# A change to a kernel

A Trainium2 kernel in raw Bass. Each change is traced through the code before it is run; then its result is given, and at the end why.

## The inputs

The reference program's inputs, by name, type and shape:

~~~text
x: float32 [4, 512, 256]
ctx_768: float32 [4, 64, 192]
L0_xattn_pre_w1: float32 [192, 256]
L0_xattn_pre_w2: float32 [256, 256]
L0_xattn_norm_w: float32 [4, 256]
L0_xattn_in_proj_w: float32 [4, 1024, 256]
L0_xattn_conv_w: float32 [4, 512, 4]
L0_xattn_conv_b: float32 [4, 512]
L0_xattn_x_proj_w: float32 [4, 48, 512]
L0_xattn_dt_proj_w: float32 [4, 512, 16]
L0_xattn_dt_proj_b: float32 [4, 512]
L0_xattn_A_log: float32 [4, 512, 16]
L0_xattn_D_param: float32 [4, 512]
L0_xattn_out_proj_w: float32 [4, 256, 512]
L0_xattn_final_norm_w: float32 [256]
L1_xattn_ln1_w: float32 [256]
L1_xattn_ln1_b: float32 [256]
L1_xattn_ln2_w: float32 [192]
L1_xattn_ln2_b: float32 [192]
L1_xattn_ln3_w: float32 [256]
L1_xattn_ln3_b: float32 [256]
L1_xattn_Wq: float32 [256, 256]
L1_xattn_Wkv: float32 [192, 512]
L1_xattn_Wproj: float32 [256, 256]
L1_xattn_bproj: float32 [256]
L1_xattn_W1: float32 [256, 1024]
L1_xattn_b1: float32 [1024]
L1_xattn_W2: float32 [1024, 256]
L1_xattn_b2: float32 [256]
~~~

## The kernel

This version passes the check below. Parts that the changes do not touch are left out, as marked.

~~~python
from contextlib import ExitStack
import concourse.bass as bass
from concourse import mybir
F32 = mybir.dt.float32
BF16 = mybir.dt.bfloat16
U32 = mybir.dt.uint32
ALU = mybir.AluOpType
ACT = mybir.ActivationFunctionType
AX_X = mybir.AxisListType.X
P = 128
B = 4
S = 512
PRE = 64
T = PRE + S
HALF = T // 2
D = 256
KD = D // P
DC = 192
KC = 2
PC = DC // KC
DI = 2 * D
ET = DI // P
NS = 16
R = D // 16
NX = R + 2 * NS
TAPS = 4
L = 4
UNITS = L * B
W = ET * T
BANK = 512
EPS = 1e-5
SMALL = 2.0 ** -6
HEADS = 16
HD = D // HEADS
GH = 8
# ... lines 36 to 39 left out
def mamba_xattn_kernel(nc, xT, ctxT, pre_w1, pre_w2, norm_w, in_w, conv_w, conv_b, x_w, dt_w, dt_b,
                       a_log, d_skip, out_w, fin_w, ln1, ln2, ln3, wq, wkv, wproj, bproj, w1, b1, w2, b2,
                       outT):
    with ExitStack() as top:
        def sb(name, shape, dt=F32, ctx=top):
            return ctx.enter_context(nc.sbuf_tensor(name, shape, dt))
        def sem(name):
            return top.enter_context(nc.semaphore(name))
        h = sb("h", [P, KD, B, T])
        ones = sb("ones", [P, P])
        ident = sb("ident", [P, P])
        mamba_layers(nc, top, h, ones, ident, xT, ctxT, pre_w1, pre_w2, norm_w, in_w, conv_w, conv_b,
                     x_w, dt_w, dt_b, a_log, d_skip, out_w)
        attention_block(nc, top, h, ones, ident, ctxT, fin_w, ln1, ln2, ln3, wq, wkv, wproj, bproj,
                        w1, b1, w2, b2, outT)
def mamba_layers(nc, top, h, ones, ident, xT, ctxT, pre_w1, pre_w2, norm_w, in_w, conv_w, conv_b,
                 x_w, dt_w, dt_b, a_log, d_skip, out_w):
    with ExitStack() as ctx:
        def sb(name, shape, dt=F32):
            return ctx.enter_context(nc.sbuf_tensor(name, shape, dt))
        def psum(name, shape):
            return ctx.enter_context(nc.psum_tensor(name, shape, F32))
        def sem(name):
            return top.enter_context(nc.semaphore(name))
        w_in = sb("w_in", [P, KD, 2 * DI])
        w_out = sb("w_out", [P, ET, D])
        w_x = sb("w_x", [P, ET, NX])
        w_dt = sb("w_dt", [NX, DI])
        NPA = ET * TAPS + ET + ET + KD
        par_all = sb("par_all", [P, L, NPA])
        par = sb("par", [P, NPA])
        dskip = sb("dskip", [P, L, ET])
        nega_all = sb("nega_all", [P, L, ET * NS])
        nega = sb("nega", [P, ET * NS])
        cw = lambda et, k: par[:, et * TAPS + k:et * TAPS + k + 1]
        cb = lambda et: par[:, ET * TAPS + et:ET * TAPS + et + 1]
        dtb = lambda et: par[:, ET * TAPS + ET + et:ET * TAPS + ET + et + 1]
        nw = lambda kd: par[:, ET * TAPS + 2 * ET + kd:ET * TAPS + 2 * ET + kd + 1]
        xc = [sb(f"xc{p}", [P, ET, T]) for p in range(2)]
        sz = [sb(f"sz{p}", [P, ET, T]) for p in range(2)]
# ... lines 80 to 90 stand in the diff
        xdbl = sb("xdbl", [NX, T])
        rest = sb("rest", [2 * NS, T])
        pick = sb("pick", [3 * 2 * NS, 2 * NS], BF16)
        dA = [sb(f"dA{p}", [P, ET, T]) for p in range(2)]
        st = [sb(f"st{p}", [P, ET, T]) for p in range(SLOTS)]
        Bs = [sb(f"Bs{p}", [P, T]) for p in range(2)]
        Cs = [sb(f"Cs{p}", [P, T]) for p in range(SLOTS)]
# ... lines 98 to 101 left out
        cT = flat1[0:PC, 0:KC * B * PRE].rearrange("p (k t) -> p k t", k=KC)
        p1 = flat1[:, 512:512 + KD * B * PRE].rearrange("p (k t) -> p k t", k=KD)
        y_ps = psum("y_ps", [P, 5 * BANK])
        bc_ps = psum("bc_ps", [P, 2, BANK])
        pj_ps = psum("pj_ps", [P, BANK])
        x_in = sem("x_in")
        pre_in = sem("pre_in")
        par_in = sem("par_in")
        wA_in = sem("wA_in")
        wO_in = sem("wO_in")
        consts = sem("consts")
        zeroed = sem("zeroed")
# ... lines 114 to 120 left out
        squares = sem("squares")
        ss_mm = sem("ss_mm")
        ln_ms = sem("ln_ms")
        rstd_ok = sem("rstd_ok")
        xn_ok = sem("xn_ok")
        xi_mm = sem("xi_mm")
        xraw_ok = sem("xraw_ok")
        conv_op = sem("conv_op")
        z_mm = sem("z_mm")
        z_copied = sem("z_copied")
        sz_ok = sem("sz_ok")
        xc_ok = sem("xc_ok")
        xp_mm = sem("xp_mm")
        xdbl_ok = sem("xdbl_ok")
        part_op = sem("part_op")
        dt_mm = sem("dt_mm")
        dtx_ok = sem("dtx_ok")
        sp_act = sem("sp_act")
        sp_op = sem("sp_op")
        ser_op = sem("ser_op")
        u_ok = sem("u_ok")
        bc_mm = sem("bc_mm")
        b_ok = sem("b_ok")
        c_ok = sem("c_ok")
        dA_ok = sem("dA_ok")
        dbu_ok = sem("dbu_ok")
        scanned = sem("scanned")
# ... lines 148 to 163 stand in the diff
                unit(2 * j + 1, 1, True)
                unit(2 * j + 2, 0, True)
            unit(UNITS - 1, (UNITS - 1) % 2, False)
        block = ctx.enter_context(nc.Block())
        @block.sync
        def _(sp):
# ... lines 170 to 173 left out
            for src, n in ((conv_w, ET * TAPS), (conv_b, ET), (dt_b, ET), (norm_w, KD)):
                sp.dma_start(par_all[:, :, o:o + n], src.rearrange("p (l e) -> p l e", l=L)).then_inc(par_in, 16)
                o += n
            sp.dma_start(h[:, 0, :, PRE:T], xT[0:P].rearrange("p (b t) -> p b t", b=B)).then_inc(x_in, 16)
            sp.dma_start(h[:, 1, :, PRE:T], xT[P:D].rearrange("p (b t) -> p b t", b=B)).then_inc(x_in, 16)
            def load_a(l):
                sp.dma_start(w_in[:], in_w[l].rearrange("(k p) e -> p k e", p=P)).then_inc(wA_in, 16)
                sp.dma_start(w_x[:], x_w[l].rearrange("(k p) e -> p k e", p=P)).then_inc(wA_in, 16)
                sp.dma_start(w_dt[2 * NS:NX, :], dt_w[l]).then_inc(wA_in, 16)
            def load_o(l):
                sp.dma_start(w_out[:], out_w[l].rearrange("(k p) e -> p k e", p=P)).then_inc(wO_in, 16)
            load_a(0)
            sp.dma_start(nega_all[:], a_log.rearrange("p (l e) -> p l e", l=L)).then_inc(par_in, 16)
            sp.dma_start(dskip[:], d_skip.rearrange("p (l e) -> p l e", l=L)).then_inc(par_in, 16)
            load_o(0)
            with sp.Fori(1, L) as l:
                sp.wait_ge(dt_mm, 2 * ET * B * l)
                sp.wait_ge(z_mm, 2 * ET * B * l)
                load_a(l)
                sp.wait_ge(op_mm, 2 * KD * B * l)
                load_o(l)
        @block.gpsimd
        def _(pool):
            nc.gpsimd.memset(ident[:], 0.0).then_inc(consts, 1)
            nc.gpsimd.memset(pick[:], 0.0).then_inc(consts, 1)
            pool.wait_ge(consts, 2)
            nc.gpsimd.affine_select(out=ident[:], in_=ident[:], compare_op=ALU.not_equal, fill=1.0, base=0,
                                    pattern=[[-1, P]], channel_multiplier=1).then_inc(consts, 1)
            for q in range(3):
                part = pick[2 * NS * q:2 * NS * (q + 1), :]
# ... lines 204 to 281 stand in the diff
                        pe.wait_ge(part_op, PART * (i + 1))
                    if not (isinstance(i, int) and i == 0 and n == 0):
                        pe.wait_ge(c_ok, NS * i + n)
                else:
                    pe.wait_ge(b_ok, NS * i + n + 1)
                row = which * NS + n
                for half in range(2):
                    mm = nc.tensor.matmul(bc_ps[:, half, 0:HALF], pick[:, row:row + 1].broadcast_to([96, P]),
                                          bcs[p][:, hs(half)], start=True, stop=True)
                mm.then_inc(bc_mm, 1)
            def state_sum(i, n, cs):
                if n == 0 and 0 in cs:
                    if not (isinstance(i, int) and i == 0):
                        pe.wait_ge(y_out, i)
                if 0 in cs:
                    pe.wait_ge(c_mul, NS * i + n + 1)
                s = st[n % SLOTS][:].rearrange("p e t -> p (e t)")
                for c in cs:
                    lo, hi = c * BANK, min(W, (c + 1) * BANK)
# ... lines 301 to 319 stand in the diff
                    old = (i, n - LAG) if n >= LAG else (i - 1, n - LAG + NS)
                    have = n >= LAG or not (isinstance(i, int) and i == 0)
                    if go:
                        spread(*nxt, 0)
                    todo[0]()
                    if go:
                        spread(*nxt, 1)
                    if have:
                        state_sum(*old, (0, 1, 2))
                    todo[1]()
                    if have:
                        state_sum(*old, (3, 4))
                    todo[2]()
            pe.wait_ge(pre_in, 48)
            for m in range(KD):
                for k in range(KC):
                    mm = nc.tensor.matmul(y_ps[:, m * BANK:m * BANK + B * PRE], pw1[:, k, m * P:m * P + P],
                                          cT[:, k, :], start=k == 0, stop=k == KC - 1)
                mm.then_inc(pre_mm, 1)
            pe.wait_ge(pre_act, KD)
            for m in range(KD):
                for k in range(KD):
                    mm = nc.tensor.matmul(y_ps[:, (2 + m) * BANK:(2 + m) * BANK + B * PRE],
# ... lines 343 to 399 stand in the diff
                if not (isinstance(k, int) and k == 0):
                    act.wait_ge(sp_op, 2 * k)
                nc.scalar.activation(sq, h[:, :, bsel, :], ACT.Square).then_inc(squares, 1)
            def finish_rstd(k):
                act.wait_ge(ln_ms, 2 * k + 2)
                nc.scalar.activation(rstd[:], rstd[:], ACT.Exp, scale=-0.5).then_inc(rstd_ok, 1)
            def silus(k, p):
# ... lines 407 to 419 stand in the diff
                act.wait_ge(sp_act, SP_ACT * k + 3 * g + 2)
                nc.scalar.activation(dt[p][:, e, :], wexp[:, e, :], ACT.Ln, bias=1.0).then_inc(sp_act, 1)
            def decay(i, p, n, ets):
                if 0 in ets:
                    if n == 0:
                        act.wait_ge(sp_op, 2 * (i + 1))
                        if not (isinstance(i, int) and i == 0):
                            act.wait_ge(dA_ok, NS * i)
                        layer = i // B
                        nc.scalar.activation(nega[:], nega_all[:, layer, :], ACT.Copy).then_inc(nega_cur, 1)
                        act.wait_ge(nega_cur, i + 1)
                    if not (isinstance(i, int) and i == 0 and n < 2):
                        act.wait_ge(scanned, NS * i + n - 1)
                for et in ets:
                    a = nc.scalar.activation(dA[n % 2][:, et, 1:T], dt[p][:, et, 1:T], ACT.Exp,
                                             scale=nega[:, et * NS + n:et * NS + n + 1])
                if ET - 1 in ets:
                    a.then_inc(dA_ok, 1)
            def take_row(i, n, which):
                act.wait_ge(bc_mm, 2 * (NS * i + n) + which + 1)
                if which == 0:
                    if not (isinstance(i, int) and i == 0 and n < 2):
                        act.wait_ge(dbu_ok, NS * i + n - 1)
                    dst, ok = Bs[n % 2], b_ok
                else:
                    if not (isinstance(i, int) and i == 0 and n < SLOTS):
                        act.wait_ge(c_mul, NS * i + n - SLOTS + 1)
# ... lines 447 to 474 stand in the diff
                        take_row(nxt[0], nxt[2], 1)
                        decay(*nxt, (1, 2))
                    todo[1]()
                    if go:
                        decay(*nxt, (3,))
                    todo[2]()
                    if ahead:
                        after_step(i + 1, q, n)
            for m in range(KD):
                act.wait_ge(pre_mm, m + 1)
                nc.scalar.activation(p1[:, m, :], y_ps[:, m * BANK:m * BANK + B * PRE],
                                     ACT.Silu).then_inc(pre_act, 1)
            nc.scalar.preload_act_table_set(LN_EXP)
            act.wait_ge(par_in, 96)
# ... lines 489 to 505 stand in the diff
                if not (isinstance(k, int) and k == 0):
                    dve.wait_ge(dtx_ok, 2 * ET * k)
                nc.vector.tensor_copy(par[:], par_all[:, k // B, :]).then_inc(par_cur, 1)
                dve.wait_ge(par_cur, k + 1)
            def norm(k):
                dve.wait_ge(rstd_ok, k + 1)
                for kd in range(KD):
                    a = nc.vector.scalar_tensor_tensor(out=xn[:, kd, :], in0=h[:, kd, k % B, :], scalar=nw(kd),
                                                       in1=rstd[:], op0=ALU.mult, op1=ALU.mult)
# ... lines 515 to 530 stand in the diff
                dve.wait_ge(xdbl_ok, 2 * k + 2)
                if not (isinstance(k, int) and k < 2):
                    dve.wait_ge(c_ok, NS * (k - 1))
                part = [bcs[p][n * j:n * j + n, :] for j in range(3)]
                src = xdbl[0:n, :]
                for j in range(3):
                    nc.vector.tensor_copy(part[j], src).then_inc(part_op, 1)
                    dve.wait_ge(part_op, PART * k + 2 * j + 1)
                    if j < 2:
# ... lines 540 to 580 stand in the diff
                for n in range(NS):
                    s = n % SLOTS
                    dve.wait_ge(b_ok, NS * i + n + 1)
                    if n == 0:
                        dve.wait_ge(u_ok, 2 * (i + 1))
                    if not (first and n < SLOTS):
                        dve.wait_ge(y_mm, NS * i + n - SLOTS + 1)
                    nc.vector.tensor_tensor(st[s][:], u[p][:], Bs[n % 2][:].unsqueeze(1).broadcast_to([P, ET, T]),
                                            ALU.mult).then_inc(dbu_ok, 1)
# ... lines 590 to 620 stand in the diff
                                      y_ps[:, (2 + m) * BANK:(2 + m) * BANK + B * PRE].rearrange(
                                          "p (b t) -> p b t", b=B)).then_inc(h_pre, 1)
            dve.wait_ge(a_exp, 1)
            nc.vector.tensor_scalar(nega_all[:], nega_all[:], -1.0, None, ALU.mult).then_inc(a_neg, 1)
            dve.wait_ge(par_in, 96)
            dve.wait_ge(x_in, 32)
            copy_params(0)
            norm(0)
# ... lines 629 to 640 stand in the diff
        def sb(name, shape, dt=F32):
            return ctx.enter_context(nc.sbuf_tensor(name, shape, dt))
        def psum(name, shape):
            return ctx.enter_context(nc.psum_tensor(name, shape, F32))
        def sem(name):
            return top.enter_context(nc.semaphore(name))
        CT = B * PRE
# ... lines 648 to 664 left out
        eps = sb("eps_l1", [P, 1])
# ... lines 666 to 670 left out
        vdup = sb("vdup", [P, B, D])
# ... lines 672 to 674 left out
        sq = sb("sq_l1", [P, KD, S])
# ... lines 676 to 678 left out
        xn = sb("xn_l1", [P, KD, S])
# ... lines 680 to 690 left out
        w_in = sem("l1_w_in")
        c_in = sem("l1_c_in")
        consts = sem("l1_consts")
        zeroed = sem("l1_zeroed")
# ... lines 695 to 714 left out
        xn_ok = sem("l1_xn_ok")
# ... lines 716 to 721 left out
        NAMES = [u for u, _ in USES]
        N_USES = len(USES) - 1
        N_ACT = sum(e == "act" for _, e in USES)
        N_DVE = sum(e == "dve" for _, e in USES)
# ... lines 726 to 728 left out
        def taken(b, use):
            at = NAMES.index(use)
            who = USES[at][1]
            n = sum(e == who for _, e in USES[:at + 1])
            return (by_act, N_ACT * b + n) if who == "act" else (by_dve, N_DVE * b + n)
        def before(use):
            at = NAMES.index(use) - 2
            ago = 0 if at >= 0 else 1
            at %= len(USES)
            if USES[at][1] is None:
                at -= 2
            return NAMES[at], ago
# ... lines 741 to 744 left out
        def _(sp):
# ... lines 746 to 748 left out
            for t, src in ((fin_s, fin_w), (ln1_s, ln1), (ln3_s, ln3), (bp_s, bproj), (b1_s, b1), (b2_s, b2)):
                sp.dma_start(t[:], src).then_inc(w_in, 16)
            for t, src in ((wq_s, wq), (wp_s, wproj), (w1_s, w1), (w2_s, w2)):
                sp.dma_start(t[:], src.rearrange("(k p) e -> p k e", p=P)).then_inc(w_in, 16)
            with sp.Fori(0, B) as b:
                for kd in range(KD):
                    sp.wait_ge(*taken(b, f"y{kd}"))
                    sp.dma_start(outT[kd, b], res[:, kd, :]).then_inc(stored, 16)
            sp.wait_ge(stored, 16 * KD * B)
        @block.gpsimd
        def _(pool):
# ... lines 760 to 768 left out
            pool.wait_ge(kv_out, G + 2 * B)
            vd = vdup[:].rearrange("p b (g j two c) -> p b g j two c", g=G, j=PG, two=2)
            vb = vblk[:].rearrange("p g (j c) -> p g j c", c=160)
            with pool.Fori(0, B) as b:
                pool.wait_ge(sc_mm, QT * b)
                for g in range(G):
                    k = nc.gpsimd.tensor_tensor(
                        kblk[:, g], kT[:, g, bass.ts(b, PRE)].unsqueeze(1).broadcast_to([P, GH, PRE]), kmask[:],
                        ALU.mult)
# ... lines 778 to 780 left out
                for odd in range(2):
                    if odd:
                        pool.wait_ge(vblk_ok, 2 * b + 1)
                    rows = slice(PRE * odd, PRE * odd + PRE)
# ... lines 785 to 790 left out
        def _(pe):
            def begin(b, use):
                prev, ago = before(use)
                if not (ago and isinstance(b, int) and b == 0):
                    pe.wait_ge(*taken(b - ago, prev))
            def project(b, use, pairs, cols=S):
                begin(b, use)
                for n, (lhsT, rhs) in enumerate(pairs):
                    mm = nc.tensor.matmul(bank(use)[:, 0:cols], lhsT, rhs, start=n == 0, stop=n == len(pairs) - 1)
                mm.then_inc(pj_mm, 1)
            pe.wait_ge(c_in, 48)
            pe.wait_ge(zeroed, 2)
            for k in range(KC):
                mm = nc.tensor.matmul(pj[0][:, 0:CT], ones_c[:], cT[:, k, :], start=k == 0, stop=k == KC - 1)
            mm.then_inc(c_mm, 1)
            pe.wait_ge(c_act, 1)
            for k in range(KC):
                mm = nc.tensor.matmul(pj[1][:, 0:CT], ones_c[:], cq[:, k, :], start=k == 0, stop=k == KC - 1)
            mm.then_inc(c_mm, 1)
            pe.wait_ge(c_act, 5)
            for g in range(G):
                for k in range(KC):
                    mm = nc.tensor.matmul(pj[g][:, 0:CT], wkv_s[:, k, g * P:g * P + P], cT[:, k, :],
                                          start=k == 0, stop=k == KC - 1)
                mm.then_inc(c_mm, 1)
            for b in range(B):
                for odd in range(2):
                    for k in range(KC):
                        mm = nc.tensor.matmul(sc[b % 2][:].rearrange("p h k -> p (h k)")[
# ... lines 820 to 822 left out
                    mm.then_inc(c_mm, 1)
            pe.wait_ge(kv_out, G + 2 * B)
            pe.wait_ge(w_in, 160)
            def mean_of(t):
                return [(ones[:], t[:, k, :]) for k in range(KD)]
            def scores(b, t):
                if not (isinstance(b, int) and b == 0 and t < 2):
                    pe.wait_ge(shifted, QT * b + t - 1)
                for g in range(G):
                    mm = nc.tensor.matmul(sc[t % 2][:, g * GH:(g + 1) * GH, :].rearrange("p h k -> p (h k)"),
                                          qT[:, g, t * P:t * P + P], kblk[:, g].rearrange("p h k -> p (h k)"),
                                          start=True, stop=True)
                mm.then_inc(sc_mm, 1)
            def turn(b, t):
# ... lines 837 to 839 left out
                for j in range(PAIRS):
                    mm = nc.tensor.transpose(tp[:, j, :], e[:, j, :], ident[:])
                mm.then_inc(tp_mm, 1)
            def sequence(b):
# ... lines 844 to 849 left out
                pe.wait_ge(xn_ok, 2 * b + 1)
# ... lines 851 to 870 left out
                pe.wait_ge(xn_ok, 2 * b + 2)
# ... lines 872 to 880 left out
        def _(act):
            def rstd(b, use, nth):
                act.wait_ge(pj_mm, filled(b, use))
                act.wait_ge(xh_ok, 3 * b + nth)
                nc.scalar.activation(rs[:], bank(use)[:], ACT.Ln, bias=eps[:, 0:1]).then_inc(by_act, 1)
                act.wait_ge(*taken(b, use))
                nc.scalar.activation(rs[:], rs[:], ACT.Exp, scale=-0.5).then_inc(rs_ok, 1)
            def shift(b, nth, ln):
                act.wait_ge(xh_ok, 3 * b + nth)
                for k in range(KD):
                    a = nc.scalar.activation(xn[:, k, :], xm[:, k, :], ACT.Identity,
                                             bias=ln[:, KD + k:KD + k + 1])
                a.then_inc(xn_ok, 1)
# ... lines 894 to 897 left out
            nc.scalar.activation(crs[:], pj[1][0:PC, 0:CT], ACT.Ln, bias=eps[0:PC, 0:1]).then_inc(c_act, 1)
# ... lines 899 to 901 left out
            for k in range(KC):
                nc.scalar.activation(cT[:, k, :], cT[:, k, :], ACT.Identity,
                                     bias=ln2_s[:, KC + k:KC + k + 1]).then_inc(c_act, 1)
            for g in range(G):
                act.wait_ge(c_mm, 3 + g)
                nc.scalar.activation(kT[:, g, :], pj[g][:, 0:CT], ACT.Copy).then_inc(kv_out, 1)
            for b in range(B):
                for odd in range(2):
                    act.wait_ge(c_mm, 2 + G + 2 * b + odd + 1)
                    rows = slice(odd * PRE, odd * PRE + PRE)
                    nc.scalar.activation(vdup[rows, b, :], sc[b % 2][:].rearrange("p h k -> p (h k)")[
                        rows, b // 2 * BANK:b // 2 * BANK + D], ACT.Copy).then_inc(kv_out, 1)
            act.wait_ge(w_in, 160)
            def sequence(b):
# ... lines 916 to 937 left out
                for m in range(KH):
                    act.wait_ge(pj_mm, filled(b, f"h{m}"))
                    nc.scalar.activation(hT[:, m, :], bank(f"h{m}")[:], ACT.Gelu,
                                         bias=b1_s[:, m:m + 1]).then_inc(by_act, 1)
# ... lines 942 to 949 left out
        def _(dve):
# ... lines 951 to 1054 left out
~~~

## The check

Each version is built for the chip and then run in the instruction-level simulator with its race detector on. The run must end, and the outputs must be finite and agree with the reference within bounds. A version can fail by a data race, a semaphore race, a deadlock, NaN or inf, wrong values, a read of memory that it has not written, or a refusal by the build. The simulator fills memory that was never written with NaN and refuses most reads of bytes that still belong to an earlier tile.

## Change 1, to the kernel above

~~~diff
--- before.py
+++ after.py
@@ -80,11 +80,11 @@
         dt = [sb(f"dt{p}", [P, ET, T]) for p in range(2)]
         u = [sb(f"u{p}", [P, ET, T]) for p in range(2)]
         bcs = [sb(f"bcs{p}", [3 * 2 * NS, T], BF16) for p in range(2)]
-        xraw = sb("xraw", [P, 2, TAPS - 1 + T])
         wexp = sb("wexp", [P, ET, T])
         ser = sb("ser", [P, ET, T])
         xn = wexp[:, 0:KD, :]
         sq = ser[:, 0:KD, :]
+        xraw = [wexp[:, 2, :], wexp[:, 3, :], ser[:, 2, :], ser[:, 3, :]]
         rstd = sb("rstd", [P, T])
         eps = sb("eps", [P, 1])
         carrier = sb("carrier", [P, 1])
@@ -148,16 +148,30 @@
         c_mul = sem("c_mul")
         y_mm = sem("y_mm")
         y_out = sem("y_out")
+        y_skip = sem("y_skip")
         gated = sem("gated")
         op_mm = sem("op_mm")
+        op_out = sem("op_out")
         res_ok = sem("res_ok")
         SP_ACT, SER, PART = 6, 10, 5
-        PLAN = ((0, "ss", (0, 1)), (3, "op", (0, 1, 2)), (4, "op", (3,)), (4, "xi", (0, 1)),
-                (5, "xi", (2, 3, 4)), (6, "xi", (5, 6, 7)), (7, "z", (0, 1, 2)), (8, "z", (3, 4, 5)),
-                (9, "z", (6, 7)), (10, "xp", (0, 1)), (11, "dt", (0, 1, 2)), (12, "dt", (3, 4, 5)),
-                (13, "dt", (6, 7)))
+        PLAN = ((0, "ss", (0, 1)), (2, "xi", (0, 1, 2)), (3, "xi", (3, 4, 5)), (4, "xi", (6, 7)), (4, "op", (0,)),
+                (5, "op", (1, 2, 3)), (6, "z", (0, 1, 2)), (7, "z", (3, 4, 5)), (8, "z", (6, 7)),
+                (9, None, (0,)), (9, "xp", (0, 1)), (10, "dt", (0, 1, 2)), (11, "dt", (3, 4, 5)),
+                (12, "dt", (6, 7)))
+        plan = [[(kind, c) if kind else None for at, kind, cs in PLAN if at == n for c in cs] for n in range(NS)]
+        KINDS = {"ss": (ss_mm, ln_ms, 2), "xi": (xi_mm, xraw_ok, 2 * ET), "z": (z_mm, z_copied, 2 * ET),
+                 "xp": (xp_mm, xdbl_ok, 2), "dt": (dt_mm, dtx_ok, 2 * ET), "op": (op_mm, op_out, 2 * KD)}
         LAG = 2
         hs = lambda half: slice(HALF * half, HALF * half + HALF)
+        def chunks(i, ahead):
+            has_op = not (isinstance(i, int) and i < 1)
+            return [[m if m and (has_op if m[0] == "op" else ahead) else None for m in step] for step in plan]
+        def of_unit(i, m):
+            return i - 1 if m[0] == "op" else i + 1
+        def made(i, m):
+            return KINDS[m[0]][0], KINDS[m[0]][2] * of_unit(i, m) + m[1] + 1
+        def emptied(i, m):
+            return KINDS[m[0]][1], KINDS[m[0]][2] * of_unit(i, m) + m[1] + 1
         def over_units(eng, unit):
             unit(0, 0, True)
             with eng.Fori(0, (UNITS - 2) // 2) as j:
@@ -204,78 +218,93 @@
                 pool.wait_ge(consts, 3 + q)
                 nc.gpsimd.affine_select(out=part, in_=part, compare_op=ALU.not_equal, fill=1.0, base=0,
                                         pattern=[[-1, 2 * NS]], channel_multiplier=1).then_inc(consts, 1)
-            def unit(i, par_, ahead):
+            def skip(m, p):
+                pool.wait_ge(y_out, m + 1)
+                for et in range(ET):
+                    a = nc.gpsimd.scalar_tensor_tensor(out=dt[p][:, et, :], in0=xc[p][:, et, :],
+                                                       scalar=dskip[:, m // B, et:et + 1],
+                                                       in1=dt[p][:, et, :], op0=ALU.mult, op1=ALU.add)
+                a.then_inc(y_skip, 1)
+            def gate(m, p):
+                pool.wait_ge(y_skip, m + 1)
+                pool.wait_ge(sz_ok, m + 1)
+                nc.gpsimd.tensor_tensor(xc[p][:], dt[p][:], sz[p][:], ALU.mult).then_inc(gated, 1)
+            def residual(m, p):
+                pool.wait_ge(op_out, 2 * KD * (m + 1))
+                t = h[:, :, m % B, :]
+                nc.gpsimd.tensor_tensor(t, t, dt[p][:, 0:KD, :], ALU.add).then_inc(res_ok, 1)
+            def scaled_input(k, p, g):
+                e = slice(2 * g, 2 * g + 2)
+                pool.wait_ge(sp_op, 2 * k + g + 1)
+                nc.gpsimd.tensor_tensor(u[p][:, e, :], dt[p][:, e, :], xc[p][:, e, :],
+                                        ALU.mult).then_inc(u_ok, 1)
+            def unit(i, p, ahead):
+                q = 1 - p
+                before = not (isinstance(i, int) and i == 0)
                 for n in range(NS):
                     s = n % SLOTS
+                    if ahead and n in (14, 15):
+                        scaled_input(i + 1, q, n - 14)
                     pool.wait_ge(c_ok, NS * i + n + 1)
                     pool.wait_ge(scanned, NS * i + n + 1)
                     nc.gpsimd.tensor_tensor(st[s][:], st[s][:], Cs[s][:].unsqueeze(1).broadcast_to([P, ET, T]),
                                             ALU.mult).then_inc(c_mul, 1)
+                    if before and n == 2:
+                        skip(i - 1, q)
+                    if before and n == 3:
+                        gate(i - 1, q)
+                    if before and n == 7:
+                        residual(i - 1, q)
+            pool.wait_ge(par_in, 96)
+            scaled_input(0, 0, 0)
+            scaled_input(0, 0, 1)
             over_units(pool, unit)
+            last = UNITS - 1
+            skip(last, last % 2)
+            gate(last, last % 2)
+            residual(last, last % 2)
         @block.tensor
         def _(pe):
-            def chunk_free(k, m):
+            def chunk(i, q, m, before):
                 kind, c = m
+                half, et = c % 2, c // 2
+                o = pj_ps[:, 0:HALF]
+                if before:
+                    pe.wait_ge(*emptied(*before))
                 if kind == "ss":
                     if c == 0:
-                        pe.wait_ge(dtx_ok, 2 * ET * k)
-                    else:
-                        pe.wait_ge(ln_ms, 2 * k + c)
-                elif kind == "xi":
-                    if c == 0:
-                        pe.wait_ge(ln_ms, 2 * k + 2)
-                        pe.wait_ge(res_ok, 2 * KD * (k - 1)) if not (isinstance(k, int) and k < 2) else None
-                    else:
-                        pe.wait_ge(xraw_ok, 2 * ET * k + c)
-                elif kind == "z":
-                    pe.wait_ge(z_copied if c else xraw_ok, 2 * ET * k + (c or 2 * ET))
-                elif kind == "xp":
-                    pe.wait_ge(xdbl_ok if c else z_copied, 2 * k + c if c else 2 * ET * k + 2 * ET)
-                elif kind == "dt":
-                    pe.wait_ge(dtx_ok if c else xdbl_ok, 2 * ET * k + c if c else 2 * k + 2)
-            def proj_chunk(k, p, m):
-                kind, c = m
-                half = c % 2
-                et = c // 2
-                chunk_free(k, m)
-                o = pj_ps[:, 0:HALF]
-                if kind == "ss":
-                    if c == 0:
-                        pe.wait_ge(squares, k + 1)
-                    for kd in range(KD):
-                        mm = nc.tensor.matmul(o, ones[:], sq[:, kd, hs(half)], start=kd == 0, stop=kd == KD - 1)
-                    mm.then_inc(ss_mm, 1)
+                        pe.wait_ge(squares, i + 2)
+                    pairs = [(ones[:], sq[:, kd, hs(half)]) for kd in range(KD)]
                 elif kind in ("xi", "z"):
                     if m == ("xi", 0):
-                        pe.wait_ge(xn_ok, k + 1)
-                        pe.wait_ge(wA_in, 48 * (k // B + 1))
+                        pe.wait_ge(xn_ok, i + 2)
+                        pe.wait_ge(wA_in, 48 * ((i + 1) // B + 1))
                     col = (et + (ET if kind == "z" else 0)) * P
-                    for kd in range(KD):
-                        mm = nc.tensor.matmul(o, w_in[:, kd, col:col + P], xn[:, kd, hs(half)],
-                                              start=kd == 0, stop=kd == KD - 1)
-                    mm.then_inc(xi_mm if kind == "xi" else z_mm, 1)
+                    pairs = [(w_in[:, kd, col:col + P], xn[:, kd, hs(half)]) for kd in range(KD)]
                 elif kind == "xp":
                     if c == 0:
-                        pe.wait_ge(xc_ok, k + 1)
-                    for e in range(ET):
-                        mm = nc.tensor.matmul(pj_ps[0:NX, 0:HALF], w_x[:, e, :], xc[p][:, e, hs(half)],
-                                              start=e == 0, stop=e == ET - 1)
-                    mm.then_inc(xp_mm, 1)
+                        pe.wait_ge(xc_ok, i + 2)
+                    o = pj_ps[0:NX, 0:HALF]
+                    pairs = [(w_x[:, e, :], xc[q][:, e, hs(half)]) for e in range(ET)]
                 elif kind == "dt":
-                    nc.tensor.matmul(o, w_dt[2 * NS:NX, et * P:et * P + P], xdbl[2 * NS:NX, hs(half)],
-                                     start=True, stop=True).then_inc(dt_mm, 1)
-            def out_chunk(m, p, c, bank_free):
-                if c == 0:
-                    pe.wait_ge(gated, m + 1)
-                    pe.wait_ge(wO_in, 16 * (m // B + 1))
-                    bank_free()
-                else:
-                    pe.wait_ge(res_ok, 2 * KD * m + c)
-                kd, half = c // 2, c % 2
-                for e in range(ET):
-                    mm = nc.tensor.matmul(pj_ps[:, 0:HALF], w_out[:, e, kd * P:kd * P + P], xc[p][:, e, hs(half)],
-                                          start=e == 0, stop=e == ET - 1)
-                mm.then_inc(op_mm, 1)
+                    pairs = [(w_dt[2 * NS:NX, et * P:et * P + P], xdbl[2 * NS:NX, hs(half)])]
+                elif kind == "op":
+                    if c == 0:
+                        pe.wait_ge(gated, i)
+                        pe.wait_ge(wO_in, 16 * ((i - 1) // B + 1))
+                    pairs = [(w_out[:, e, et * P:et * P + P], xc[q][:, e, hs(half)]) for e in range(ET)]
+                for n, (lhsT, rhs) in enumerate(pairs):
+                    mm = nc.tensor.matmul(o, lhsT, rhs, start=n == 0, stop=n == len(pairs) - 1)
+                mm.then_inc(KINDS[kind][0], 1)
+            def with_before(i, ahead):
+                before = (i - 1, ("dt", 2 * ET - 1)) if not (isinstance(i, int) and i < 0) else None
+                out = []
+                for step in chunks(i, ahead):
+                    out.append([])
+                    for m in step:
+                        out[-1].append(m and (m, before))
+                        before = (i, m) if m else before
+                return out
             def spread(i, p, n, which):
                 if which == 0:
                     if n == 0:
@@ -301,19 +330,11 @@
                     mm = nc.tensor.matmul(y_ps[:, lo:hi], ident[:], s[:, lo:hi], start=n == 0, stop=n == NS - 1)
                 if 4 in cs:
                     mm.then_inc(y_mm, 1)
-            plan = [[] for _ in range(NS)]
-            for step, kind, cs in PLAN:
-                plan[step] += [(kind, c) for c in cs]
             def unit(i, p, ahead):
                 q = 1 - p
+                steps = with_before(i, ahead)
                 for n in range(NS):
-                    todo = [m for m in plan[n] if ahead or m[0] == "op"]
-                    if isinstance(i, int) and i == 0:
-                        todo = [m for m in todo if m[0] != "op"]
-                    free = (lambda: pe.wait_ge(ln_ms, 2 * i + 4)) if ahead else \
-                        (lambda: pe.wait_ge(dtx_ok, 2 * ET * UNITS))
-                    todo = [(lambda m=m: out_chunk(i - 1, q, m[1], free)) if m[0] == "op"
-                            else (lambda m=m: proj_chunk(i + 1, q, m)) for m in todo]
+                    todo = [(lambda m=m: chunk(i, q, *m)) if m else (lambda: None) for m in steps[n]]
                     todo += [lambda: None] * (3 - len(todo))
                     go = n < NS - 1 or ahead
                     nxt = (i, p, n + 1) if n < NS - 1 else (i + 1, q, 0)
@@ -343,57 +364,56 @@
                                           pw2[:, k, m * P:m * P + P], p1[:, k, :],
                                           start=k == 0, stop=k == KD - 1)
                 mm.then_inc(pre_mm, 1)
-            pe.wait_ge(zeroed, 5)
+            pe.wait_ge(zeroed, 4)
             pe.wait_ge(consts, 6)
-            for step in plan:
+            for step in with_before(-1, True):
                 for m in step:
-                    if m[0] != "op":
-                        proj_chunk(0, 0, m)
+                    if m:
+                        chunk(-1, 0, *m)
             spread(0, 0, 0, 0)
             spread(0, 0, 0, 1)
             over_units(pe, unit)
             for n in range(NS - LAG, NS):
                 state_sum(UNITS - 1, n, range(5))
             for c in range(2 * KD):
-                out_chunk(UNITS - 1, (UNITS - 1) % 2, c,
-                          lambda: pe.wait_ge(res_ok, 2 * KD * (UNITS - 1)))
+                chunk(UNITS, (UNITS - 1) % 2, ("op", c),
+                      (UNITS, ("op", c - 1)) if c else (UNITS - 1, ("op", 2 * KD - 1)))
         @block.scalar
         def _(act):
-            def take_chunk(k, p, m):
+            def take_chunk(i, q, m):
                 kind, c = m
                 half, et = c % 2, c // 2
+                k = i + 1
                 src = pj_ps[:, 0:HALF]
+                func, bias = ACT.Copy, 0.0
+                act.wait_ge(*made(i, m))
                 if kind == "ss":
-                    act.wait_ge(ss_mm, 2 * k + c + 1)
                     if c == 0 and not (isinstance(k, int) and k == 0):
                         act.wait_ge(xn_ok, k)
-                    nc.scalar.activation(rstd[:, hs(half)], src, ACT.Ln, bias=eps[:, 0:1]).then_inc(ln_ms, 1)
+                    dst, func, bias = rstd[:, hs(half)], ACT.Ln, eps[:, 0:1]
                 elif kind == "xi":
-                    act.wait_ge(xi_mm, 2 * ET * k + c + 1)
-                    if half == 0:
-                        if et >= 2:
-                            act.wait_ge(conv_op, TAPS * (ET * k + et - 1))
-                        elif not (isinstance(k, int) and k == 0):
-                            act.wait_ge(conv_op, TAPS * (ET * k - 2 + et + 1))
-                    nc.scalar.activation(xraw[:, et % 2, TAPS - 1 + half * HALF:TAPS - 1 + (half + 1) * HALF],
-                                         src, ACT.Copy).then_inc(xraw_ok, 1)
+                    dst = xraw[et][:, hs(half)]
                 elif kind == "z":
-                    act.wait_ge(z_mm, 2 * ET * k + c + 1)
                     if c == 0 and not (isinstance(k, int) and k < 2):
                         act.wait_ge(gated, k - 1)
-                    nc.scalar.activation(sz[p][:, et, hs(half)], src, ACT.Copy).then_inc(z_copied, 1)
+                    dst = sz[q][:, et, hs(half)]
                 elif kind == "xp":
-                    act.wait_ge(xp_mm, 2 * k + c + 1)
                     if c == 0 and not (isinstance(k, int) and k == 0):
                         act.wait_ge(part_op, PART * k)
                         act.wait_ge(dt_mm, 2 * ET * k)
-                    nc.scalar.activation(xdbl[:, hs(half)], pj_ps[0:NX, 0:HALF], ACT.Copy).then_inc(xdbl_ok, 1)
+                    src, dst = pj_ps[0:NX, 0:HALF], xdbl[:, hs(half)]
                 elif kind == "dt":
-                    act.wait_ge(dt_mm, 2 * ET * k + c + 1)
-                    if c == 0 and not (isinstance(k, int) and k < 2):
-                        act.wait_ge(dbu_ok, NS * (k - 1))
-                    nc.scalar.activation(u[p][:, et, hs(half)], src, ACT.Identity,
-                                         bias=dtb(et)).then_inc(dtx_ok, 1)
+                    if c == 0:
+                        act.wait_ge(xc_ok, k + 1)
+                    dst, func, bias = u[q][:, et, hs(half)], ACT.Identity, dtb(et)
+                elif kind == "op":
+                    dst = dt[q][:, et, hs(half)]
+                nc.scalar.activation(dst, src, func, bias=bias).then_inc(KINDS[kind][1], 1)
+            def take_y(m, p):
+                act.wait_ge(y_mm, NS * (m + 1))
+                act.wait_ge(dA_ok, NS * (m + 1))
+                nc.scalar.activation(dt[p][:].rearrange("p e t -> p (e t)"), y_ps[:, 0:W],
+                                     ACT.Copy).then_inc(y_out, 1)
             def square(k, bsel):
                 if not (isinstance(k, int) and k < 2):
                     act.wait_ge(scanned, NS * (k - 2) + 6)
@@ -407,13 +427,17 @@
                 act.wait_ge(z_copied, 2 * ET * k + 2 * ET)
                 nc.scalar.activation(sz[p][:], sz[p][:], ACT.Silu).then_inc(sz_ok, 1)
                 act.wait_ge(conv_op, TAPS * ET * (k + 1))
-                nc.scalar.activation(xc[p][:], xc[p][:], ACT.Silu).then_inc(xc_ok, 1)
+                if not (isinstance(k, int) and k < 2):
+                    act.wait_ge(op_mm, 2 * KD * (k - 1))
+                nc.scalar.activation(xc[p][:], u[p][:], ACT.Silu).then_inc(xc_ok, 1)
                 nc.scalar.preload_act_table_set(LN_EXP)
             def softplus(k, p, g):
                 e = slice(2 * g, 2 * g + 2)
                 act.wait_ge(dtx_ok, 2 * ET * k + ET * (g + 1))
                 if g == 0:
                     act.wait_ge(z_mm, 2 * ET * (k + 1))
+                    if not (isinstance(k, int) and k < 2):
+                        act.wait_ge(res_ok, k - 1)
                 nc.scalar.activation(wexp[:, e, :], u[p][:, e, :], ACT.Abs).then_inc(sp_act, 1)
                 act.wait_ge(sp_act, SP_ACT * k + 3 * g + 1)
                 nc.scalar.activation(wexp[:, e, :], wexp[:, e, :], ACT.Exp, scale=-1.0).then_inc(sp_act, 1)
@@ -447,28 +471,30 @@
                     dst, ok = Cs[n % SLOTS], c_ok
                 nc.scalar.activation(dst[:].rearrange("p (a c) -> p a c", a=2), bc_ps[:, :, 0:HALF],
                                      ACT.Copy).then_inc(ok, 1)
-            evac = [[(kind, c) for step, kind, cs in PLAN if step == n and kind != "op" for c in cs]
-                    for n in range(NS)]
             def after_step(k, p, n):
                 if n == 0:
                     finish_rstd(k)
-                elif n == 9:
+                elif n == 8:
                     silus(k, p)
+                elif n == 11:
+                    softplus(k, p, 0)
                 elif n == 12:
-                    softplus(k, p, 0)
-                elif n == 13:
                     softplus(k, p, 1)
             def unit(i, p, ahead):
                 q = 1 - p
+                steps = chunks(i, ahead)
                 for n in range(NS):
                     nxt = (i, p, n + 1) if n < NS - 1 else (i + 1, q, 0)
                     go = n < NS - 1 or ahead
                     if n == 0 and ahead:
                         square(i + 1, (i + 1) % B)
-                    todo = [(lambda m=m: take_chunk(i + 1, q, m)) for m in evac[n]] if ahead else []
+                    todo = [(lambda m=m: take_chunk(i, q, m)) if m else (lambda: None) for m in steps[n]]
                     todo += [lambda: None] * (3 - len(todo))
                     if go:
                         take_row(nxt[0], nxt[2], 0)
+                    if n == LAG and not (isinstance(i, int) and i == 0):
+                        take_y(i - 1, q)
+                    if go:
                         decay(*nxt, (0,))
                     todo[0]()
                     if go:
@@ -489,17 +515,21 @@
             nc.scalar.activation(nega_all[:], nega_all[:], ACT.Exp).then_inc(a_exp, 1)
             act.wait_ge(h_pre, KD)
             act.wait_ge(x_in, 32)
-            act.wait_ge(zeroed, 5)
+            act.wait_ge(zeroed, 4)
             square(0, 0)
-            for n, step in enumerate(evac):
+            for n, step in enumerate(chunks(-1, True)):
                 for m in step:
-                    take_chunk(0, 0, m)
+                    if m:
+                        take_chunk(-1, 0, m)
                 after_step(0, 0, n)
             act.wait_ge(a_neg, 1)
             take_row(0, 0, 0)
             decay(0, 0, 0, (0, 1, 2, 3))
             take_row(0, 0, 1)
             over_units(act, unit)
+            take_y(UNITS - 1, (UNITS - 1) % 2)
+            for c in range(2 * KD):
+                take_chunk(UNITS, (UNITS - 1) % 2, ("op", c))
         @block.vector
         def _(dve):
             def copy_params(k):
@@ -515,16 +545,16 @@
                 a.then_inc(xn_ok, 1)
             def conv(k, p, et):
                 if et == 0 and not (isinstance(k, int) and k < 2):
-                    dve.wait_ge(op_mm, 2 * KD * (k - 1))
+                    dve.wait_ge(dbu_ok, NS * (k - 1))
                 dve.wait_ge(xraw_ok, 2 * (ET * k + et) + 2)
                 base = TAPS * (ET * k + et)
-                nc.vector.tensor_scalar(xc[p][:, et, :], xraw[:, et % 2, TAPS - 1:TAPS - 1 + T],
-                                        cw(et, TAPS - 1), cb(et), ALU.mult, ALU.add).then_inc(conv_op, 1)
+                nc.vector.tensor_scalar(u[p][:, et, :], xraw[et], cw(et, TAPS - 1), cb(et),
+                                        ALU.mult, ALU.add).then_inc(conv_op, 1)
                 for j in range(1, TAPS):
                     dve.wait_ge(conv_op, base + j)
-                    s = TAPS - 1 - j
-                    nc.vector.scalar_tensor_tensor(out=xc[p][:, et, :], in0=xraw[:, et % 2, s:s + T],
-                                                   scalar=cw(et, s), in1=xc[p][:, et, :],
+                    o = u[p][:, et, j:T]
+                    nc.vector.scalar_tensor_tensor(out=o, in0=xraw[et][:, 0:T - j],
+                                                   scalar=cw(et, TAPS - 1 - j), in1=o,
                                                    op0=ALU.mult, op1=ALU.add).then_inc(conv_op, 1)
             def split(k, p):
                 n = 2 * NS
@@ -540,41 +570,30 @@
                         nc.vector.tensor_tensor(rest[:], src, part[j], ALU.subtract).then_inc(part_op, 1)
                         dve.wait_ge(part_op, PART * k + 2 * j + 2)
                         src = rest[:]
-            def softplus(k, p, g):
+            def softplus(k, p, g, ops):
                 e = slice(2 * g, 2 * g + 2)
                 w, s, l, x = wexp[:, e, :], ser[:, e, :], dt[p][:, e, :], u[p][:, e, :]
-                dve.wait_ge(sp_act, SP_ACT * k + 3 * g + 3)
-                nc.vector.tensor_scalar(s, w, 1.0 / 3.0, -0.5, ALU.mult, ALU.add).then_inc(ser_op, 1)
-                dve.wait_ge(ser_op, SER * k + 5 * g + 1)
-                nc.vector.tensor_tensor(s, s, w, ALU.mult).then_inc(ser_op, 1)
-                dve.wait_ge(ser_op, SER * k + 5 * g + 2)
-                nc.vector.scalar_tensor_tensor(out=s, in0=s, scalar=1.0, in1=w, op0=ALU.add,
-                                               op1=ALU.mult).then_inc(ser_op, 1)
-                dve.wait_ge(ser_op, SER * k + 5 * g + 3)
-                nc.vector.tensor_scalar(w, w, SMALL, None, ALU.is_lt).then_inc(ser_op, 1)
-                dve.wait_ge(ser_op, SER * k + 5 * g + 4)
-                nc.vector.memset(carrier[:], 0.0)
-                nc.vector.copy_predicated(l, w.bitcast(U32), s).then_inc(ser_op, 1)
-                dve.wait_ge(ser_op, SER * k + 5 * g + 5)
-                nc.vector.scalar_tensor_tensor(out=l, in0=x, scalar=0.0, in1=l, op0=ALU.max,
-                                               op1=ALU.add).then_inc(sp_op, 1)
-                dve.wait_ge(sp_op, 2 * k + g + 1)
-                nc.vector.tensor_tensor(x, l, xc[p][:, e, :], ALU.mult).then_inc(u_ok, 1)
-            def y_evac(m, p):
-                dve.wait_ge(y_mm, NS * (m + 1))
-                for et in range(ET):
-                    a = nc.vector.scalar_tensor_tensor(out=xc[p][:, et, :], in0=xc[p][:, et, :],
-                                                       scalar=dskip[:, m // B, et:et + 1],
-                                                       in1=y_ps[:, et * T:et * T + T], op0=ALU.mult, op1=ALU.add)
-                a.then_inc(y_out, 1)
-                dve.wait_ge(y_out, m + 1)
-                dve.wait_ge(sz_ok, m + 1)
-                nc.vector.tensor_tensor(xc[p][:], xc[p][:], sz[p][:], ALU.mult).then_inc(gated, 1)
-            def residual(m, c):
-                dve.wait_ge(op_mm, 2 * KD * m + c + 1)
-                kd, half = c // 2, c % 2
-                t = h[:, kd, m % B, hs(half)]
-                nc.vector.tensor_tensor(t, t, pj_ps[:, 0:HALF], ALU.add).then_inc(res_ok, 1)
+                if 0 in ops:
+                    dve.wait_ge(sp_act, SP_ACT * k + 3 * g + 3)
+                    nc.vector.tensor_scalar(s, w, 1.0 / 3.0, -0.5, ALU.mult, ALU.add).then_inc(ser_op, 1)
+                if 1 in ops:
+                    dve.wait_ge(ser_op, SER * k + 5 * g + 1)
+                    nc.vector.tensor_tensor(s, s, w, ALU.mult).then_inc(ser_op, 1)
+                if 2 in ops:
+                    dve.wait_ge(ser_op, SER * k + 5 * g + 2)
+                    nc.vector.scalar_tensor_tensor(out=s, in0=s, scalar=1.0, in1=w, op0=ALU.add,
+                                                   op1=ALU.mult).then_inc(ser_op, 1)
+                if 3 in ops:
+                    dve.wait_ge(ser_op, SER * k + 5 * g + 3)
+                    nc.vector.tensor_scalar(w, w, SMALL, None, ALU.is_lt).then_inc(ser_op, 1)
+                if 4 in ops:
+                    dve.wait_ge(ser_op, SER * k + 5 * g + 4)
+                    nc.vector.memset(carrier[:], 0.0)
+                    nc.vector.copy_predicated(l, w.bitcast(U32), s).then_inc(ser_op, 1)
+                if 5 in ops:
+                    dve.wait_ge(ser_op, SER * k + 5 * g + 5)
+                    nc.vector.scalar_tensor_tensor(out=l, in0=x, scalar=0.0, in1=l, op0=ALU.max,
+                                                   op1=ALU.add).then_inc(sp_op, 1)
             def unit(i, p, ahead):
                 q = 1 - p
                 first = isinstance(i, int) and i == 0
@@ -590,31 +609,26 @@
                     if n == 0:
                         if ahead:
                             copy_params(i + 1)
-                    if n == LAG and not first:
-                        y_evac(i - 1, q)
                     dve.wait_ge(dA_ok, NS * i + n + 1)
                     dve.wait_ge(dbu_ok, NS * i + n + 1)
                     f = st[s][:].rearrange("p e t -> p (e t)")
                     nc.vector.tensor_tensor_scan(f, dA[n % 2][:].rearrange("p e t -> p (e t)"), f, 0.0,
                                                  ALU.mult, ALU.add).then_inc(scanned, 1)
-                    if not first and n in (3, 4):
-                        for c in ((0, 1, 2), (3,))[n - 3]:
-                            residual(i - 1, c)
                     if ahead:
-                        if n == 0:
+                        if n == 1:
                             norm(i + 1)
-                        for et in {4: (0,), 5: (1,), 6: (2, 3)}.get(n, ()):
-                            conv(i + 1, q, et)
-                        if n == 10:
+                        if 3 <= n < 3 + ET:
+                            conv(i + 1, q, n - 3)
+                        if n == 11:
                             split(i + 1, q)
-                        if n in (13, 14):
-                            softplus(i + 1, q, n - 13)
+                        for g, ops in {12: ((0, (0, 1, 2, 3)),), 13: ((0, (4, 5)), (1, (0, 1))),
+                                       14: ((1, (2, 3, 4, 5)),)}.get(n, ()):
+                            softplus(i + 1, q, g, ops)
             nc.vector.memset(ones[:], 1.0 / D).then_inc(zeroed, 1)
-            nc.vector.memset(xraw[:, :, 0:TAPS - 1], 0.0).then_inc(zeroed, 1)
             nc.vector.memset(dA[0][:, :, 0:1], 0.0).then_inc(zeroed, 1)
             nc.vector.memset(dA[1][:, :, 0:1], 0.0).then_inc(zeroed, 1)
             nc.vector.memset(eps[:], EPS).then_inc(zeroed, 1)
-            dve.wait_ge(zeroed, 5)
+            dve.wait_ge(zeroed, 4)
             for m in range(KD):
                 dve.wait_ge(pre_mm, KD + m + 1)
                 nc.vector.tensor_copy(h[:, m, :, 0:PRE],
@@ -629,12 +643,9 @@
             for et in range(ET):
                 conv(0, 0, et)
             split(0, 0)
-            softplus(0, 0, 0)
-            softplus(0, 0, 1)
+            softplus(0, 0, 0, range(6))
+            softplus(0, 0, 1, range(6))
             over_units(dve, unit)
-            y_evac(UNITS - 1, (UNITS - 1) % 2)
-            for c in range(2 * KD):
-                residual(UNITS - 1, c)
 def attention_block(nc, top, h, ones, ident, ctxT, fin_w, ln1, ln2, ln3, wq, wkv, wproj, bproj,
                     w1, b1, w2, b2, outT):
     with ExitStack() as ctx:
~~~

### Trace

1. Hunks in order.
- Buffers: `xraw` stops being a padded buffer and becomes four views, `wexp[:,2]`, `wexp[:,3]`, `ser[:,2]`, `ser[:,3]`.
- Semaphores and plan: `y_skip` and `op_out` are new, `PLAN` is reordered, and the `KINDS`, `chunks`, `made`, `emptied` tables appear.
- Pool: gains `skip`, `gate`, `residual`, `scaled_input` (on `dt`, `xc`, `sz`, `u`, `h`).
- PE: one `chunk` with a `before` chain on `pj_ps`; `zeroed` becomes 4.
- ACT: `take_chunk` also evacuates "op" into `dt`; `take_y` copies `y_ps` to `dt`; Silu goes `u` to `xc`; softplus waits on `res_ok`.
- DVE: conv writes `u`; softplus is split by ops; `y_evac` and `residual` go; norm moves to n=1.

2. Is the single bank `pj_ps` protected by the chain? For i=-1, `before` starts None, then follows the plan. ss0 has no predecessor, ss1 waits `ln_ms`≥1, xi0 waits `ln_ms`≥2. For i=0 it starts at `(-1, ("dt", 7))`, giving `dtx_ok`≥8·0+7+1=8. For i=5, the first op chunk follows xi7, so `xraw_ok`≥8·6+8=56; op1 waits `op_out`≥4·4+1=17; z0 follows op3, waiting 20. In unit 15, only op remains: op0 waits `dtx_ok`≥8·15+8=128, the total. The epilogue starts from `op_out`≥4·14+4=60. Each evacuation waits `made`, with the matching number. The bank has only PE and ACT on it.

3. Do the slots fit the three `todo` entries? n=4 holds xi6, xi7, op0; n=5 holds op1..3; n=9 holds None, xp0, xp1. None is handled on both engines. Three is the most.

4. Aliased `xraw`. ACT writes `ser[:,2]` for unit k; the old reader is DVE softplus of k-1. `square` has `act.wait_ge(sp_op, 2 * k)` ahead of all xi evacuations, and both groups of k-1 are then finished. In the other direction, ACT's Abs overwrites `wexp[:,2:4]` at n=11 and 12, after `act.wait_ge(conv_op, TAPS * ET * (k + 1))` in `silus` at n=8. `ser[:,2:4]` is rewritten by DVE after `sp_act`, which follows the same wait. `xn` in `wexp[:,0:2]` is protected by `z_mm`≥8(k+1), and `sq` by the ss matmuls, evacuations and `rstd_ok` chain.

5. Does convolution lose its padding? The first op fills all of `u[p][:, et, :]`; tap j adds `xraw[et][:, 0:T - j]` into `u[..., j:T]` with weight TAPS-1-j. That is zero padding on the left, and no column is unwritten. Each tap waits `conv_op` base+j. Dropping the padding memset leaves ones, two dA, eps: exactly four `zeroed` increments.

6. `u[q]` reuse. conv(k) waits `dbu_ok`≥NS(k-1), which is all of unit k-2; at k=2 that is 16. Silu reads `u` after all conv ops, and dt evacuation overwrites it after `xc_ok`≥k+1. DVE op 5 reads `x` before `sp_op`; Pool's `scaled_input` waits 2k+g+1. The groups touch disjoint slices. DVE's first st product waits `u_ok`≥2(i+1).

7. `xc[q]` reuse. Silu for k waits `op_mm`≥4(k-1), so unit k-2's output matmuls have read it. At k=5 this is 16, units 0 to 3. The gate of k-2 was waited on by those matmuls. xp reads wait `xc_ok`.

8. `dt[q]` has the most users. `take_y(m)` waits `y_mm`≥16(m+1): PE waited `c_mul`, and Pool issued its `scaled_input` before the last `c_mul` of unit m-1, so the dt reads precede it; decay reads are covered by `dA_ok`≥16(m+1). skip waits `y_out`≥m+1; gate waits `y_skip`≥m+1, so the Pool write-to-read is closed even with the eight cores unordered, as the Trainium skill warns in its GPSIMD page. op evacuation overwrites `dt[q][:,0:2]` only after `op_mm`, behind `gated`≥i. residual waits `op_out`≥4(m+1). The new Ln into `dt[q]` lies behind `res_ok`≥k-1: in unit i=1, k=2 needs 1, supplied by residual(0).

9. Does `h` lose its order now that residual leaves DVE? square(k) reads `h[:, :, k % B]`, last written by residual(k-4). Its `scanned` wait no longer says anything about that. However softplus(k-1), earlier on ACT, waited `res_ok`≥k-2, covering residual(k-3). For k=4, softplus(3) waited 2 and only residual(0) is needed. norm inherits it through `rstd_ok`. Concurrent residual(i-1) and norm(i+1) touch different b.

10. `y_ps`. PE's n=0 product into it waits `y_out`≥i; take_y increments once per unit. `y_mm` rises on chunk 4 only, so the copy of 2304 columns follows all five. Multi-bank ScalarE reads are permitted by the Trainium skill's advanced engine details (TRN2 reads several PSUM banks in one instruction). ACT cannot meet a PE write there.

11. `sz`: z0 waits `gated`≥k-1, gate of k-2, the last use of that parity. `xdbl` and `par` retain `part_op`, `dt_mm` and `dtx_ok` waits. Dropped PE waits `res_ok` belonged to DVE reads of `pj_ps` which no longer exist.

12. Deadlock in a middle unit? ACT n=2 take_y needs PE's n=1 state_sum(i-1,15), needing Pool's last `c_mul` of i-1: no later ACT work. PE n=2 xi0 needs norm at DVE n=1, needing finish_rstd at ACT n=0 and dA(i,1), also ACT n=0. PE n=4 op0 needs the Pool gate at n=3, needing scan 3 and C row 3, both fed by ACT n=2. Pool n=7 residual needs ACT n=5. DVE n=12 needs ACT n=11's group 0; `ser_op` within n=13 runs 4, 5, then group 1 waits 6. Pool n=14 needs DVE n=13, and n=15 needs DVE n=14, placed before those steps' own c_mul. DVE's slot waits at n=14 need `y_mm` several steps back; `SLOTS` itself is not printed, but its use is unchanged. ACT n=15 decay needs `sp_op` from DVE n=14. No cycle.

13. Weights: xi0 waits 48((i+1)//4+1) and op0 16((i-1)//4+1). At i=5, `load_o(1)` is required; it was issued after `op_mm`≥16, reached in unit 4. The last op waits 64, the total.

14. Tail: take_y(15) waits `y_mm`≥256 from the final state_sums; Pool skip waits `y_out` 16, gate, then PE op chunks, ACT evacuations and residual on `op_out` 64. It ends.

15. Legality. Pool operands are all SBUF. `scalar_tensor_tensor` on GpSimd with a [P,1] pointer and in-place output is new; the Trainium skill does not say whether the build takes it. Copy with `bias=0.0` is an immediate. `pool.wait_ge(par_in, 96)` covers `dskip`. Space shrinks with `xraw` gone.

16. Weighing: no race, stuck wait or value change follows. The riskiest new access is Pool's write of `h`, closed for square by `act.wait_ge(res_ok, k - 1)`; next is the GpSimd opcode, left as build risk. The version is expected to pass.

Verdict before the run: it passes the check (chance of passing: 77 in 100).

### Result

The version was refused by the build.

~~~text
ValueError: I-205: Engine Pool is invalid for TensorScalarPtr instruction. Must be DVE. A scalar_tensor_tensor runs only on the Vector engine (DVE), and the compiler refuses the program. Use nc.vector.scalar_tensor_tensor
  line 261, in _: over_units(pool, unit)
  line 178, in over_units: unit(2 * j + 1, 1, True)
  line 253, in unit: skip(i - 1, q)
  line 224, in skip: a = nc.gpsimd.scalar_tensor_tensor(out=dt[p][:, et, :], in0=xc[p][:, et, :],
~~~

## Trying a fix

The build refuses `nc.gpsimd.scalar_tensor_tensor` in `skip`, reached from `skip(i - 1, q)`: the instruction runs only on DVE. Step 15 of the trace named this opcode as a build risk and let it pass. The change set it off by moving `y_evac`'s skip product from DVE to Pool. A repair that keeps this work on Pool has to form `xc * dskip + dt` with instructions that Pool takes. `tensor_tensor` is one: this kernel already uses it there with broadcast inputs. The product can go in place into `xc[p]`, which `gate` overwrites next. The add reads that product, so it needs a completion wait between them, and `y_skip` then counts two per unit. Returning the work to DVE would undo the change. No other printed Pool line uses this opcode.

~~~diff
--- before.py
+++ after.py
@@ -222,10 +222,11 @@
                 pool.wait_ge(y_out, m + 1)
                 for et in range(ET):
-                    a = nc.gpsimd.scalar_tensor_tensor(out=dt[p][:, et, :], in0=xc[p][:, et, :],
-                                                       scalar=dskip[:, m // B, et:et + 1],
-                                                       in1=dt[p][:, et, :], op0=ALU.mult, op1=ALU.add)
+                    a = nc.gpsimd.tensor_tensor(xc[p][:, et, :], xc[p][:, et, :],
+                                                dskip[:, m // B, et:et + 1].broadcast_to([P, T]), ALU.mult)
                 a.then_inc(y_skip, 1)
+                pool.wait_ge(y_skip, 2 * m + 1)
+                nc.gpsimd.tensor_tensor(dt[p][:], dt[p][:], xc[p][:], ALU.add).then_inc(y_skip, 1)
             def gate(m, p):
-                pool.wait_ge(y_skip, m + 1)
+                pool.wait_ge(y_skip, 2 * m + 2)
                 pool.wait_ge(sz_ok, m + 1)
                 nc.gpsimd.tensor_tensor(xc[p][:], dt[p][:], sz[p][:], ALU.mult).then_inc(gated, 1)
~~~

Both new instructions are Pool `tensor_tensor` on SBUF operands. `y_out` at m+1 follows every use of `u`, hence `scaled_input` and the xp matmuls that read `xc[p]`, so the in-place product overwrites nothing still needed. The waits 2m+1 and 2m+2 match two increments per unit, and only `gate` uses the latter. No space is added. The remaining risks are the broadcast of a slice at a loop-held layer and a fault that the refusal hid. Chance of passing: 83 in 100.

The patched version passed the check.

The run confirms that Pool accepts the product and add as `tensor_tensor`, with the waits on `y_skip` rewritten; the patched version was not run on a chip. The patch cures the fault for the check and keeps the work on Pool. It gives up the one-instruction multiply-add and adds one wait per unit. "Returning the work to DVE would undo the change" is too strong: it would take back one part, as `gate`, `residual` and `scaled_input` could stay on Pool.

## Why change 1 failed

The builder accepts `scalar_tensor_tensor` on the Vector engine alone; the rule comes from its message, and semaphore order and data play no part. Before the change, `y_evac` issued the same multiply-add through `nc.vector`, so the engine choice protected it. The first Pool unit does not reach the call, because `before` is False when `i` is the integer 0; the first unit inside the `Fori` does.

On a chip. The build refuses this version, so no program exists and nothing reaches a chip.

On a chip. The build refuses this version, so no program exists and nothing reaches a chip.

The trace in hindsight. Step 15 met the right line and called the GpSimd form "new", and step 16 left it as "build risk" and forecast a pass. Operand memory was checked, but acceptance of the opcode on Pool was assumed. The printed code gave a warning: the removed `y_evac` and every other printed `scalar_tensor_tensor` use `nc.vector`, while Pool's printed arithmetic is `tensor_tensor`. That contrast makes the call suspect; the rule itself has to be known, as the printed code does not state it.

Step 4 misplaces one access: with `e = slice(2 * g, 2 * g + 2)`, Abs writes `wexp[:,0:2]` at n=11 and `wexp[:,2:4]` only at n=12. Its conclusion stands, since both follow `silus` at n=8. Step 9 is wrong that the `scanned` wait in `square(k)` no longer says anything about `residual(k-4)`: the scans of unit k-2 follow `dve.wait_ge(u_ok, 2 * (i + 1))`, and Pool issues `scaled_input(k-2)` at n=14 and 15 of unit k-3, after `residual(k-4)` at n=7. The order is therefore covered twice, and the step's conclusion stands. In step 8, a shorter closure of the `dt` reads by `scaled_input` is `dve.wait_ge(u_ok, 2 * (i + 1))` ahead of the unit's first `st` product, on which `y_mm` depends. The chain on `pj_ps` in step 2 holds, with its values 56, 17, 20, 128 and 60. The patched version passed with all of the change's other moves in place.

To carry over. When a change moves an operation from `nc.vector` to `nc.gpsimd`, check that the builder accepts that opcode on Pool, apart from whether its operands are in SBUF. `scalar_tensor_tensor` is accepted only on the Vector engine.
